# A change to a kernel

A Trainium2 kernel in raw Bass. Each change is traced through the code before it is run; then its result is given, and at the end why.

## The inputs

From the reference program:

~~~python
kernel_name = 'mk_decoder_preln_d4_seqx_r8_3a02b1'
~~~

The reference program's inputs, by name, type and shape:

~~~text
x: float32 [16, 64, 128]
ctx_1024: float32 [16, 64, 128]
mask_Bx1x1xS2_ff0: float32 [16, 1, 1, 64]
L0_attn_w_qkv: float32 [384, 128]
L0_attn_w_proj: float32 [128, 128]
L0_attn_b_proj: float32 [128]
L0_attn_q_gamma: float32 [8]
L0_attn_q_beta: float32 [8]
L0_attn_k_gamma: float32 [8]
L0_attn_k_beta: float32 [8]
L0_xattn_wq: float32 [128, 128]
L0_xattn_wk: float32 [128, 128]
L0_xattn_wv: float32 [128, 128]
L0_xattn_fc_w: float32 [128, 128]
L0_xattn_fc_b: float32 [128]
L0_xattn_rel_table: float32 [511, 16]
L0_ffn_router_weight: float32 [64, 128]
L0_ffn_expert_bias: float32 [64]
L0_ffn_w1: float32 [64, 128, 64]
L0_ffn_w2: float32 [64, 64, 128]
L0_ffn_sw1: float32 [256, 128]
L0_ffn_sw2: float32 [128, 256]
L1_attn_w_qkv: float32 [128, 384]
L1_attn_scale: float32 [16, 1, 1]
L1_attn_w_out: float32 [128, 128]
L1_attn_b_out: float32 [128]
L1_xattn_tgt_bias: float32 [1, 1, 64, 64]
L1_xattn_src_wq: float32 [128, 128]
L1_xattn_src_bq: float32 [128]
L1_xattn_src_wk: float32 [128, 128]
L1_xattn_src_bk: float32 [128]
L1_xattn_src_wv: float32 [128, 128]
L1_xattn_src_bv: float32 [128]
L1_xattn_src_wo: float32 [128, 128]
L1_xattn_src_bo: float32 [128]
L1_xattn_tgt_wq: float32 [128, 128]
L1_xattn_tgt_bq: float32 [128]
L1_xattn_tgt_wk: float32 [128, 128]
L1_xattn_tgt_bk: float32 [128]
L1_xattn_tgt_wv: float32 [128, 128]
L1_xattn_tgt_bv: float32 [128]
L1_xattn_tgt_wo: float32 [128, 128]
L1_xattn_tgt_bo: float32 [128]
L1_xattn_lstm_w: float32 [384, 512]
L1_xattn_lstm_b: float32 [512]
L1_xattn_ffn_w1: float32 [128, 512]
L1_xattn_ffn_b1: float32 [512]
L1_xattn_ffn_w2: float32 [512, 128]
L1_xattn_ffn_b2: float32 [128]
L1_ffn_ln1_g: float32 [128]
L1_ffn_ln1_b: float32 [128]
L1_ffn_Wqkv: float32 [128, 384]
L1_ffn_Wproj: float32 [128, 128]
L1_ffn_ln2_g: float32 [128]
L1_ffn_ln2_b: float32 [128]
L1_ffn_Wgate: float32 [128, 8]
L1_ffn_W1: float32 [8, 128, 512]
L1_ffn_b1: float32 [8, 512]
L1_ffn_W2: float32 [8, 512, 128]
L1_ffn_b2: float32 [8, 128]
L2_attn_W: float32 [128, 128]
L2_attn_b: float32 [128]
L2_xattn_w_q: float32 [128, 128]
L2_xattn_w_k: float32 [128, 128]
L2_xattn_w_v: float32 [128, 128]
L2_xattn_w_o: float32 [128, 128]
L2_ffn_gate_w: float32 [128, 16]
L2_ffn_gate_b: float32 [16]
L2_ffn_ew1: float32 [16, 128, 256]
L2_ffn_ew3: float32 [16, 128, 256]
L2_ffn_ew2: float32 [16, 256, 128]
L2_ffn_sw1: float32 [2, 128, 256]
L2_ffn_sw3: float32 [2, 128, 256]
L2_ffn_sw2: float32 [2, 256, 128]
L3_attn_Wq: float32 [128, 1024]
L3_attn_Wk: float32 [128, 1024]
L3_attn_Wv: float32 [128, 1024]
L3_attn_Wb: float32 [128, 8]
L3_attn_Wa: float32 [128, 8]
L3_attn_A_log: float32 [8]
L3_attn_dt_bias: float32 [8]
L3_attn_Wg: float32 [128, 1024]
L3_attn_o_norm_w: float32 [128]
L3_attn_Wo: float32 [1024, 128]
L3_attn_W_fc: float32 [128, 512]
L3_attn_W_proj: float32 [512, 128]
L3_xattn_Wq: float32 [128, 128]
L3_xattn_bq: float32 [128]
L3_xattn_Wk: float32 [128, 128]
L3_xattn_bk: float32 [128]
L3_xattn_Wv: float32 [128, 128]
L3_xattn_bv: float32 [128]
L3_xattn_Wo: float32 [128, 128]
L3_xattn_bo: float32 [128]
L3_ffn_w_gate: float32 [384, 128]
L3_ffn_w_up: float32 [384, 128]
L3_ffn_w_down: float32 [128, 384]
~~~

## The kernel

This version passes the check below. Parts that the changes do not touch are left out, as marked.

~~~python
from contextlib import ExitStack, contextmanager
import numpy as np
import concourse.bass as bass
from concourse import mybir
ALU = mybir.AluOpType
ACT = mybir.ActivationFunctionType
AX = mybir.AxisListType
F32 = mybir.dt.float32
UINT = mybir.dt.uint32
INT = mybir.dt.int32
BF16 = mybir.dt.bfloat16
P = 128
SEQ = 64
BATCH = 16
TOK = BATCH * SEQ
TILES = TOK // P
# ... lines 17 to 55 left out
    at, out = 0, {}
# ... lines 57 to 104 left out
class Chain:
    def __init__(self, eng, sem, base=0):
        self.eng, self.sem, self.base, self.n = eng, sem, base, 0
    def mark(self, ins):
        ins.then_inc(self.sem, 1)
        self.n += 1
    def join(self):
        self.eng.wait_ge(self.sem, self.base + self.n)
    def step(self, ins):
        self.mark(ins)
        self.join()
def decoder_kernel(nc, d, out, first=0, last=12):
# ... lines 117 to 130 left out
    with ctx:
        PS = ctx.enter_context(nc.psum_tensor("PS", [P, 8, HALF], F32))
# ... lines 133 to 137 left out
        XN = XNR[:, :, 0:P]
        XR = sb("XR", [P, TILES, P])
        HT = sb("HT", [P, TOK])
        CT = sb("CT", [P, TOK])
        QT = sb("QT", [P, TOK])
        KT = sb("KT", [P, TOK])
# ... lines 144 to 150 left out
        mv = sb("mv", [P, TILES, 2])
        rstd = sb("rstd", [P, TILES])
        idle = sb("idle", [P, 1])
# ... lines 154 to 157 left out
        ROOM = sb("ROOM", [P, 4096])
# ... lines 159 to 170 left out
        ident = cst("ident")
# ... lines 172 to 248 left out
        def normalize(src, dst, dstT, eps, gain=None, shift=None, rms=False, counted=False, beside=None):
# ... lines 250 to 287 left out
        def normalize_twice(src, mid, dst, dstT, eps, eps2, gain=None, shift=None, rms=False, load=None):
# ... lines 289 to 351 left out
        def normalize_and_project(q_item, k_item, values, counted):
            with phase("stat", "rooted", "normed", "turned", "copied", "twice", "made", "evac", "vmade", "vevac") as (block, s):
# ... lines 354 to 390 left out
                def _(dve):
# ... lines 392 to 394 left out
                    def evacuate(item, made):
                        dst, _, _, bias, factor = item
# ... lines 397 to 410 left out
        def project(items, values=None):
            with phase("made", "evac", "twice", "vmade", "vevac") as (block, s):
# ... lines 413 to 437 left out
                def evacuate(eng, n):
                    dst, wt, src, bias, factor = items[n]
# ... lines 440 to 443 left out
                def _(dve):
                    for n in range(len(items)):
                        o, i, bias, factor = evacuate(dve, n)
# ... lines 447 to 455 left out
        def token_qk(wq, wk, wv, rotate_norm, factor):
# ... lines 457 to 465 left out
            with phase("made", "copied", "vec", "rooted", "ready", "turned", "evac", "twice", "vmade", "vevac") as (block, s):
# ... lines 467 to 488 left out
                def _(act):
# ... lines 490 to 500 left out
                    for n in range(2):
                        act.wait_ge(s["turned"], TILES * (n + 1))
                        dst = (QT, KT)[n]
# ... lines 504 to 543 left out
        def attend(wo, dst, bias=None, bias_row=None, value_bias=None, fresh=False, load=None):
            LAST = TILES + 2
            with phase("masked", "scored", "vec", "subbed", "exped", "turned", "copied", "mixed", "normed",
# ... lines 547 to 570 left out
                def _(pe):
# ... lines 572 to 623 left out
                    def turn_out(t):
                        pe.wait_ge(s["normed"], t + 1)
                        if t > 0:
                            pe.wait_ge(s["added"], t)
                        pe.transpose(PS[:, 7, P:2 * P], ON[t % 2], ident).then_inc(s["oturned"], 1)
                    def project_out(t):
                        pe.wait_ge(s["ocopied"], t + 1)
                        pe.matmul(PS[:, 7, 0:P], OT[t % 2], wo, start=True, stop=True).then_inc(s["projected"], 1)
# ... lines 632 to 659 left out
                        dve.tensor_tensor(dst[:, t, :], dst[:, t, :], PS[:, 7, 0:P], ALU.add).then_inc(s["added"], 1)
# ... lines 661 to 691 left out
        def lstm_scales(pool, sem):
            gates = lambda a: a.rearrange("p (q g u) -> p q g u", q=4, g=4)
# ... lines 694 to 700 left out
        def turn(src, dstT, scales=None):
            with phase("turned", "copied", "scaled") as (block, s):
                if scales is not None:
                    @block.gpsimd
                    def _(pool):
                        scales(pool, s["scaled"])
                @block.tensor
                def _(pe):
                    busy(pe, 7, 4)
                    for t in range(TILES):
                        pe.transpose(PS[:, t // 4, (t % 4) * P:(t % 4 + 1) * P], src[:, t, :], ident)\
                          .then_inc(s["turned"], 1)
                    busy(pe, 7, 4)
                @block.scalar
                def _(act):
                    for h in range(2):
                        act.wait_ge(s["turned"], 4 * h + 4)
                        act.activation(dstT[:, h * HALF:(h + 1) * HALF], PS[:, h, :], ACT.Copy).then_inc(s["copied"], 1)
                    act.wait_ge(s["copied"], 2)
# ... lines 720 to 915 left out
        def sparse_experts(E, rows, chunks, gated, weights, loaded, table, xs, ys, XS, YS, XT, HID, G, gain, shift, bias, b2,
# ... lines 917 to 921 left out
            first = [f"first{t}" for t in range(TILES)]
            moved_in = [f"moved_in{k}{h}" for k in range(2) for h in range(2)]
            with phase("labelled", "vec", "renamed", "second", "turned", "moved", "made", "acted", "ready", "ymade", "kept",
# ... lines 925 to 928 left out
                per = 2 if gated else 4
# ... lines 930 to 1016 left out
                def _(act):
# ... lines 1018 to 1029 left out
                    for e in range(E):
# ... lines 1031 to 1036 left out
                        else:
                            for i in range(2):
                                act.wait_ge(s["made"], 2 * e + i + 1)
                                for c in range(2):
                                    k = 2 * i + c
                                    act.activation(hid(e, k), up(e, i)[:, c, :], ACT.Gelu,
                                                   bias=bias[:, 4 * e + k:4 * e + k + 1]).then_inc(s["acted"], 1)
# ... lines 1044 to 1092 left out
                            dve.tensor_tensor(half(X), half(X), half(G[k]), ALU.add).then_inc(s["summed"], 1)
# ... lines 1094 to 1115 left out
        def l2_ffn(counted):
# ... lines 1117 to 1123 left out
            def weights(e):
# ... lines 1125 to 1177 left out
        def l2_attn(counted):
# ... lines 1179 to 1185 left out
            with phase("scored", "vec", "exped", "weighed", "mixed") as (block, s):
# ... lines 1187 to 1204 left out
                def _(act):
# ... lines 1206 to 1208 left out
                    act.activation(WW, WW, ACT.Exp).then_inc(s["exped"], 1)
# ... lines 1210 to 1226 left out
        def l0_ffn(counted):
# ... lines 1228 to 1236 left out
            halves = lambda a: a.rearrange("p (a b) -> p a b", a=2)
            UNITS, PAIRS = 8, 4
            def spread(sp, pair):
                for e in range(2):
                    row = gates_dram[2 * pair + e:2 * pair + e + 1, :].broadcast_to([64, TOK])
                    sp.dma_start(GB[pair % 4][64 * e:64 * e + 64, :], row).then_inc(gate_loaded[pair % 4], 16)
# ... lines 1243 to 1254 left out
            def shared_curves(act, made, curved):
                for c in range(2):
                    act.wait_ge(made, c + 1)
                    act.activation(halves(SH[c]), PS[:, 2 + 2 * c:4 + 2 * c, :], ACT.Gelu_apprx_tanh).then_inc(curved, 1)
                act.wait_ge(curved, 2)
            route(HT, w("L0f_router"), 64, 6, "sigmoid", 48, fetch_first, (shared_products, shared_curves))
            with phase("turned_gates", "copied_gates", "stored", "made", "acted", "ready", "ymade",
# ... lines 1262 to 1277 left out
                def _(pe):
# ... lines 1279 to 1308 left out
                    mm.then_inc(s["turned"], 1)
                @block.scalar
                def _(act):
                    act.wait_ge(s["turned_gates"], 1)
                    act.activation(halves(GF), PS[0:64, 4:6, :], ACT.Copy).then_inc(s["copied_gates"], 1)
# ... lines 1314 to 1321 left out
                def _(dve):
# ... lines 1323 to 1327 left out
                    dve.tensor_copy(halves(YT), PS[:, 6:8, :]).then_inc(s["copied"], 1)
                    dve.wait_ge(s["turned"], 1)
                    x = X[:, :, :].rearrange("p (a t) f -> p a (t f)", a=2)
                    dve.tensor_tensor(x, x, PS[:, 0:2, :], ALU.add).then_inc(s["added"], 1)
                    dve.wait_ge(s["added"], 1)
        def l1_xattn(counted):
# ... lines 1334 to 1354 left out
            def quantise_weights(dve, k, sem):
# ... lines 1356 to 1365 left out
                elif k < 6:
                    ins = dve.tensor_tensor(by32(WF)[:, h, :], raw[:, h, :], spread32(IB, h), ALU.mult)
# ... lines 1368 to 1371 left out
                elif k < 10:
                    ins = dve.scalar_tensor_tensor(out=by32(WF)[:, h, :], in0=by32(WF)[:, h, :], scalar=7.0,
                                                   in1=spread32(MB, h), op0=ALU.min, op1=ALU.mult)
                ins.then_inc(sem, 1)
            with phase("gates", "opened", "gfree", "cell", "tanhed", "made", "hidden", "quantised", "wturned",
                       "wcopied") as (block, s):
                @block.tensor
                def _(pe):
                    def inputs(step):
                        bank = PS[:, step % 2, 0:P]
# ... lines 1382 to 1391 left out
                    for step in range(1, SEQ):
# ... lines 1393 to 1396 left out
                        mm.then_inc(s["gates"], 1)
# ... lines 1398 to 1405 left out
                def _(act):
                    for step in range(SEQ):
# ... lines 1408 to 1410 left out
                        else:
                            act.wait_ge(s["gates"], step)
                        act.activation(g[:, 0:P], PS[:, step % 2, 0:P], ACT.Tanh, scale=0.5).then_inc(s["opened"], 1)
                        act.wait_ge(s["cell"], 2 * step + 2)
                        act.activation(TC, G[1 - step % 2][:, P:P + 32], ACT.Tanh, scale=0.5).then_inc(s["tanhed"], 1)
                        if step in (40, 42, 44):
                            a, b = GROUPS9[(step - 40) // 2]
                            act.wait_ge(s["wturned"], b)
                            act.activation(w("L3f_w")[:, a * P:b * P], PS[:, 4 + a // 4, 0:(b - a) * P], ACT.Copy)\
                               .then_inc(s["wcopied"], 1)
                @block.vector
                def _(dve):
# ... lines 1423 to 1442 left out
                    dve.wait_ge(s["wcopied"], 3)
            RR = [BIG[2][:, c * TOK:(c + 1) * TOK] for c in range(4)]
            with phase("made", "evac", "ymade", "based", "added") as (block, s):
                @block.tensor
                def _(pe):
# ... lines 1448 to 1455 left out
                    for t in range(TILES):
                        for c in range(4):
                            mm = pe.matmul(PS[:, 4 + t // 4, (t % 4) * P:(t % 4 + 1) * P], RR[c][:, t * P:(t + 1) * P],
# ... lines 1459 to 1461 left out
                def _(act):
                    for c in range(4):
                        for h in range(2):
                            act.wait_ge(s["made"], 2 * c + h + 1)
                            o = RR[c].rearrange("p (b s) -> p s b", b=BATCH)[:, h * 32:(h + 1) * 32, :]
                            act.activation(o, PS[:, 2 * (c % 2) + h, :].rearrange("p (s b) -> p s b", b=BATCH), ACT.Relu,
                                           scale=0.5, bias=w("c_L1x_b1")[:, c:c + 1]).then_inc(s["evac"], 1)
                @block.gpsimd
                def _(pool):
                    pool.tensor_tensor(X[:, :, :], X[:, :, :],
                                       row("L1x_b2").unsqueeze(1).broadcast_to([P, TILES, P]), ALU.add)\
                        .then_inc(s["based"], 1)
                @block.vector
                def _(dve):
                    dve.wait_ge(s["based"], 1)
                    for h in range(2):
                        dve.wait_ge(s["ymade"], 4 * h + 4)
                        x = X[:, 4 * h:4 * h + 4, :].rearrange("p t f -> p (t f)")
                        dve.tensor_tensor(x, x, PS[:, 4 + h, :], ALU.add).then_inc(s["added"], 1)
                    dve.wait_ge(s["added"], 2)
        EXTRA = sb("EXTRA", [P, 4 * TOK])
        W4 = BIG[3]
        delta_loaded = nc.alloc_semaphore("delta_loaded")
        tiles = lambda a: a.rearrange("p (t f) -> p t f", t=TILES)
        halves = lambda a: a.rearrange("p (a b) -> p a b", a=2)
        half = lambda a, g: a[:, g * HALF:(g + 1) * HALF]
        square = lambda g, t: PS[:, g, (t % 4) * P:(t % 4 + 1) * P]
        each = lambda a: a.unsqueeze(1).broadcast_to([P, TILES, P])
        def delta_heads():
            H, LV = 8, 5
            part = lambda buf, i: buf[:, i * TOK:(i + 1) * TOK]
            SIL = BIG[0][:, :].rearrange("p (t n f) -> p t n f", t=TILES, n=4)
            packed = lambda buf, i: buf[:, i * HALF:(i + 1) * HALF]
            QH, KH = (part(BIG[1], i) for i in range(2))
            DL, DA = packed(BIG[1], 4), packed(BIG[1], 5)
            LL, AT, XX, XXT = (packed(BIG[2], i) for i in range(4))
            OX = part(BIG[2], 2)
            WO, ZZ = (part(EXTRA, i) for i in range(2))
# ... lines 1500 to 1503 left out
            quarter = lambda a, g: a[:, g * 256:(g + 1) * 256]
            corner = lambda g, rows, t: PS[rows, g, (t % 4) * SEQ:(t % 4 + 1) * SEQ]
            SIDES = [slice(b * SEQ, (b + 1) * SEQ) for b in range(PER)]
            level = lambda l: CS[:, C_AT["level"][0] + l * SEQ:C_AT["level"][0] + (l + 1) * SEQ]
            OO = XN[:, :, :]
            small = ROOM[:, :]
            steps = lambda a: a.rearrange("p (t h) -> p t h", t=TILES)
# ... lines 1511 to 1516 stand in the diff
            TABLE_STEPS = 15
            def table_logits(pe, s):
                for t in range(TILES):
                    a = W_AT["L3a_b"][0]
# ... lines 1521 to 1523 left out
            def table_functions(act, s):
                act.wait_ge(s["table_logits"], 1)
                act.activation(LG, PS[:, 0, 0:128].rearrange("p (t n) -> p t n", t=TILES), ACT.Copy)\
                   .then_inc(s["table_act"], 1)
                act.wait_ge(s["table_act"], 1)
                act.activation(BETA, LG[:, :, 0:8], ACT.Sigmoid).then_inc(s["table_act"], 1)
                act.activation(EA, row("L3a_Alog"), ACT.Exp).then_inc(s["table_act"], 1)
                act.wait_ge(s["table_vec"], 2)
                act.activation(E1, NA, ACT.Exp).then_inc(s["table_act"], 1)
                act.wait_ge(s["table_vec"], 3)
                act.activation(SP, U, ACT.Ln).then_inc(s["table_act"], 1)
            def table_decays(dve, s):
                c = Chain(dve, s["table_vec"])
                wide = lambda a: a.unsqueeze(1).broadcast_to([P, TILES, 8])
# ... lines 1538 to 1549 left out
                c.step(dve.tensor_tensor(T1, T1, U, ALU.mult))
                c.step(dve.tensor_scalar(U, U, -1.0, 1.0, ALU.mult, ALU.add))
                c.step(dve.tensor_tensor(SP, SP, U, ALU.mult))
                c.step(dve.tensor_tensor(SP, SP, T1, ALU.add))
# ... lines 1554 to 1566 stand in the diff
                def all_heads(eng, head):
                    for h in range(H):
                        head(h, h < H - 1)
                @block.tensor
                def _(pe):
# ... lines 1572 to 1581 stand in the diff
                                mm = pe.matmul(PS[rows, 6 + n, :], cst(left)[rows, :], right[rows, :], start=True, stop=True)
                            mm.then_inc(s["pairs"], 1)
                    def products(bank, left, right, g):
                        for t in range(4 * g, 4 * g + 4):
                            for rows in SIDES:
                                mm = pe.matmul(corner(bank, rows, t), blocks(left)[rows, t, :], blocks(right)[rows, t, :],
                                               start=True, stop=True)
                        return mm
                    def wide_products(bank, left, right, g):
                        for t in range(4 * g, 4 * g + 4):
                            for rows in SIDES:
                                mm = pe.matmul(square(bank, t)[rows, :], blocks(left)[rows, t, :], right[rows, t, :],
                                               start=True, stop=True)
                        return mm
                    def feature_products(bank, left, right, g):
                        for t in range(4 * g, 4 * g + 4):
                            for b, rows in enumerate(SIDES):
# ... lines 1599 to 1617 stand in the diff
                                for rows in SIDES:
# ... lines 1619 to 1626 stand in the diff
                        for l in range(1, LV):
                            at("masked", l)
                            for g in range(2):
                                if l > 1:
                                    at("t_subbed", 2 * (l - 2) + g + 1)
                                else:
                                    at("xcopied", g + 1)
                                products(g, CC[l], XXT, g).then_inc(s["ymade"], 1)
                            for g in range(2):
# ... lines 1636 to 1644 stand in the diff
                        at("masked", LV)
# ... lines 1646 to 1686 stand in the diff
                        for t in range(first, last):
# ... lines 1688 to 1705 stand in the diff
                        for l in range(1, LV):
# ... lines 1707 to 1712 stand in the diff
                            at("zmade", g + 1)
                            act.activation(half(ZZ, g), PS[:, g, :], ACT.Copy).then_inc(s["zcopied"], 1)
                        for g in range(2):
# ... lines 1716 to 1732 stand in the diff
                    def spread(h):
                        for dst, mask in ((GS, "tri_str"), (GU, "tri_inc")):
                            pool.tensor_tensor(blocks(dst), cst(mask).unsqueeze(1).broadcast_to([P, TILES, SEQ]),
                                               G[:, :, bass.ds(h, 1)].broadcast_to([P, TILES, SEQ]), ALU.mult)\
                                .then_inc(s["spread"], 1)
                    def square_low(h):
                        waits(pool, h)("silued", 4)
                        pool.tensor_tensor(SQ2[:, 0:4], SIL[:, 0:4, 0:2, :], SIL[:, 0:4, 0:2, :], ALU.mult)\
# ... lines 1741 to 1753 stand in the diff
                        at("lower", 2)
# ... lines 1755 to 1813 stand in the diff
                            for g in range(2):
                                n = 2 * (l - 1) + g
                                at("t_corrected", n + 1)
                                if l > 1:
                                    at("t_subbed", n - 1)
                                dve.tensor_tensor(quarter(XXT, g), quarter(XXT, g), PS[:, 4 + g, 0:256], ALU.subtract)\
                                    .then_inc(s["t_subbed"], 1)
                                if l < LV - 1:
                                    at("x_corrected", n + 1)
                                    if l > 1:
                                        at("x_subbed", n - 1)
                                    dve.tensor_tensor(quarter(XX, g), quarter(XX, g), PS[:, 2 + g, 0:256], ALU.subtract)\
                                        .then_inc(s["x_subbed"], 1)
                        for g in range(2):
# ... lines 1828 to 1834 stand in the diff
                                c.mark(dve.bn_stats(stats[:, t, :], square(t // 4, t)))
                        c.join()
                        dve.memset(small[:, 740:741], 0.0)
                        for t in range(TILES):
# ... lines 1839 to 1874 stand in the diff
                sp.dma_start(EXTRA[:, 0:TOK], d["L3a_wo"]).then_inc(delta_loaded, 16)
            normalize_twice(X, XR, XN, HT, 1e-5, 1e-6, rms=True, load=load_delta)
            delta_heads()
            normalize(XR, XN, HT, 1e-6, rms=True)
            RR = [BIG[2][:, c * TOK:(c + 1) * TOK] for c in range(4)]
            with phase("made", "rect", "evac", "ymade", "added") as (block, s):
                @block.tensor
                def _(pe):
# ... lines 1883 to 1890 left out
                    for t in range(TILES):
                        for c in range(4):
                            mm = pe.matmul(square(4 + t // 4, t), RR[c][:, t * P:(t + 1) * P],
# ... lines 1894 to 1896 left out
                def _(act):
                    for c in range(4):
                        act.wait_ge(s["made"], c + 1)
                        act.activation(halves(RR[c]), PS[:, 2 * (c % 2):2 * (c % 2) + 2, :], ACT.Relu).then_inc(s["rect"], 1)
                        act.wait_ge(s["rect"], c + 1)
                        act.activation(RR[c], RR[c], ACT.Square).then_inc(s["evac"], 1)
                @block.vector
                def _(dve):
                    whole = lambda a: a[:, :, :].rearrange("p t f -> p (t f)")
                    dve.tensor_tensor(whole(X), whole(X), whole(XR), ALU.add).then_inc(s["added"], 1)
                    dve.wait_ge(s["added"], 1)
                    for h in range(2):
                        dve.wait_ge(s["ymade"], 4 * h + 4)
                        x = X[:, 4 * h:4 * h + 4, :].rearrange("p t f -> p (t f)")
                        dve.tensor_tensor(x, x, PS[:, 4 + h, :], ALU.add).then_inc(s["added"], 1)
                    dve.wait_ge(s["added"], 3)
        def l3_ffn(counted):
            QMAX = 32767.0
            inv_q = float(np.float32(1.0) / np.float32(QMAX))
# ... lines 1916 to 1918 left out
            def warm(pool, sem):
                pool.memset(SC, 1.0).then_inc(sem, 1)
                pool.wait_ge(sem, 1)
                pool.partition_all_reduce(SC[:, 8:9], SC[:, 0:1], P, bass.bass_isa.ReduceOp.max).then_inc(sem, 1)
# ... lines 1923 to 1933 left out
            with phase("biased", "found", "pooled", "vec", "scale", "qin", "made", "copied", "rounded", "qgate", "signed", "qup",
                       "silu", "prod", "qout", "ymade", "added", "stored") as (block, s):
                @block.sync
                def _(sp):
                    for h in range(2):
                        sp.wait_ge(s["added"], h + 1)
# ... lines 1940 to 1942 left out
                def _(pool):
                    pool.memset(BIAS, MAGIC).then_inc(s["biased"], 1)
                    for k in range(5):
                        n = 1 if k == IN else 3
                        pool.wait_ge(s["found"], (1, 4, 7, 10, 13)[k])
                        pool.partition_all_reduce(SC[:, 4 * k:4 * k + n], SC[:, 4 * k:4 * k + n], P,
                                                  bass.bass_isa.ReduceOp.max).then_inc(s["pooled"], 1)
# ... lines 1950 to 1969 left out
                def _(act):
                    for n in range(3):
                        act.wait_ge(s["made"], n + 1)
                        act.activation(both(part(GT, n)), slot(n), ACT.Copy).then_inc(s["copied"], 1)
                    act.activation(idle[:, :], idle[:, :], ACT.Sigmoid)
                    act.wait_ge(s["biased"], 1)
                    act.wait_ge(s["scale"], GATES + 1)
# ... lines 1977 to 1982 left out
                    act.wait_ge(s["scale"], UPS + 1)
# ... lines 1984 to 1986 left out
                    act.wait_ge(s["scale"], SILU + 1)
                    act.activation(part(GT, 2), part(GT, 2), ACT.Identity, bias=BIAS, scale=inverse(SILU))\
                       .then_inc(s["rounded"], 1)
                    act.wait_ge(s["scale"], OUT + 1)
# ... lines 1991 to 1993 left out
                def _(dve):
# ... lines 1995 to 1998 left out
                    def scale(k):
                        dve.wait_ge(s["pooled"], k + 1)
                        if k != IN:
                            c.step(dve.tensor_reduce(top(k), amax(k), AX.X, ALU.max))
                        m = amax(k)[:, 0:1] if k == IN else top(k)
                        c.step(dve.tensor_scalar(unit(k), m, inv_q, 1e-12, ALU.mult, ALU.max))
                        dve.reciprocal(inverse(k), unit(k)).then_inc(s["scale"], 1)
                        dve.wait_ge(s["scale"], k + 1)
                    def spread(k, dst, src):
                        return dve.tensor_scalar(dst, src, inverse(k), MAGIC, ALU.mult, ALU.add)
# ... lines 2009 to 2054 left out
                    for h in range(2):
                        dve.wait_ge(s["ymade"], h + 1)
                        x = X[:, 4 * h:4 * h + 4, :].rearrange("p t f -> p (t f)")
                        dve.tensor_tensor(x, x, PS[:, 4 + h, :], ALU.add).then_inc(s["added"], 1)
# ... lines 2059 to 2175 left out
~~~

## The check

Each version is built for the chip and then run in the instruction-level simulator with its race detector on. The run must end, and the outputs must be finite and agree with the reference within bounds. A version can fail by a data race, a semaphore race, a deadlock, NaN or inf, wrong values, a read of memory that it has not written, or a refusal by the build. The simulator fills memory that was never written with NaN and refuses most reads of bytes that still belong to an earlier tile.

## Change 1, to the kernel above

~~~diff
--- before.py
+++ after.py
@@ -1511,6 +1511,9 @@
             LG = small[:, 0:128].rearrange("p (t n) -> p t n", t=TILES)
             BETA, G, Z, E1, NA, U, SP, T1 = (steps(small[:, 128 + 64 * i:192 + 64 * i]) for i in range(8))
             RS = small[:, 700:716].rearrange("p (t n) -> p t n", t=TILES)
+            RR, RT = ([small[:, at + 16 * i:at + 16 + 16 * i].rearrange("p (t n) -> p t n", t=TILES) for i in range(2)]
+                      for at in (744, 776))
+            ROW2, ROW1, EPS = small[:, 808:816], small[:, 816:824], small[:, 742:743]
             RO = small[:, 720:728]
             EA = small[:, 730:738]
             SQ2 = small[:, 1024:3072].rearrange("p (t n f) -> p t n f", t=TILES, n=2)
@@ -1554,13 +1557,13 @@
                 c.step(dve.scalar_tensor_tensor(out=SP, in0=Z, scalar=0.0, in1=SP, op0=ALU.max, op1=ALU.add))
                 c.step(dve.scalar_tensor_tensor(out=G, in0=SP, scalar=-1.0, in1=wide(EA), op0=ALU.mult, op1=ALU.mult))
                 assert c.n == TABLE_STEPS
-            per = dict(projected=8, silued=8, squared=1, summed=1, qk_rooted=1, q_scaled=1, k_scaled=1,
+            per = dict(projected=8, silued=8, squared=1, inverted=1, weights=1, qk_rooted=1, scaled=1,
                        spread=2, pairs=2, decayed=2, turned=2, tcopied=2, weighed=2, gram=2, lower=2, level0=2,
                        other=2, xcopied=2, inner=1, attn=1, attn_masked=1, masked=LV, ymade=8, ycopied=8,
                        x_corrected=6, t_corrected=8, x_subbed=6, t_subbed=8, zmade=2, zcopied=2, wmade=2, wcopied=2,
                        vmade=2, delta=2, mixed=2, gated=1, mean_squares=1, o_rooted=1, onormed=2, oturned=2,
                        ocopied=2, out=2, added=2)
-            FRONT, REST = 5, 20
+            gram_bank = lambda h: 4 if h == 0 else 6
             with phase(*per, "vec", "table_logits", "table_act", "table_vec") as (block, s):
                 def waits(eng, h):
                     return lambda name, n: eng.wait_ge(s[name], h * per[name] + n)
@@ -1572,10 +1575,15 @@
                     def project_tile(h, t):
                         if t >= 2:
                             waits(pe, h)("silued", t - 1)
+                        elif h > 0:
+                            waits(pe, h)("decayed", t + 1)
                         pe.matmul(PS[:, 6 + t % 2, :], HT[:, t * P:(t + 1) * P], W4[:, bass.ts(h, HALF)],
                                   start=True, stop=True).then_inc(s["projected"], 1)
                     def pairs(h):
-                        waits(pe, h)("silued", TILES)
+                        if h == 0:
+                            waits(pe, h)("silued", TILES)
+                        else:
+                            waits(pe, h - 1)("attn", 1)
                         for n, (left, right) in enumerate((("tri_inc", GS), ("tri_str", GU))):
                             waits(pe, h)("spread", n + 1)
                             for rows in SIDES:
@@ -1599,19 +1607,42 @@
                                 c = slice(t * P + b * SEQ, t * P + (b + 1) * SEQ)
                                 mm = pe.matmul(corner(bank, rows, t), left[:, c], right[:, c], start=True, stop=True)
                         return mm
-                    def head(h, more):
-                        at = waits(pe, h)
-                        at("k_scaled", 1)
+                    def turn(h):
+                        waits(pe, h)("silued", TILES)
+                        first = 0 if h == 0 else 6
                         for t in range(TILES):
-                            mm = pe.transpose(square(t // 4, t), SIL[:, t, 1, :], ident)
+                            mm = pe.transpose(square(first + t // 4, t), SIL[:, t, 1, :], ident)
                         mm.then_inc(s["turned"], 1)
-                        at("tcopied", 1)
-                        at("q_scaled", 1)
-                        for g in range(2):
-                            feature_products(4 + g, KH, KH, g).then_inc(s["gram"], 1)
+                        if h > 0:
+                            waits(pe, h - 1)("wcopied", 2)
                         for t in range(TILES):
                             mm = pe.transpose(square(2 + t // 4, t), SIL[:, t, 0, :], ident)
                         mm.then_inc(s["turned"], 1)
+                    def gram(h):
+                        waits(pe, h)("tcopied", 1)
+                        for g in range(2):
+                            feature_products(gram_bank(h) + g, KH, KH, g).then_inc(s["gram"], 1)
+                    def turn_out(h):
+                        if h < H - 1:
+                            waits(pe, h + 1)("tcopied", 2)
+                        for g in range(2):
+                            waits(pe, h)("onormed", g + 1)
+                            for t in range(4 * g, 4 * g + 4):
+                                mm = pe.transpose(square(2 + g, t), OO[:, t, :], ident)
+                            mm.then_inc(s["oturned"], 1)
+                    def project_out(h):
+                        for g in range(2):
+                            waits(pe, h)("ocopied", g + 1)
+                            for t in range(4 * g, 4 * g + 4):
+                                mm = pe.matmul(square(4 + g, t), tiles(OX)[:, t, :], WO[:, bass.ts(h, P)],
+                                               start=True, stop=True)
+                            mm.then_inc(s["out"], 1)
+                    def head(h, more):
+                        at = waits(pe, h)
+                        if h > 0:
+                            turn_out(h - 1)
+                        else:
+                            at("tcopied", 1)
                         for g in range(2):
                             at("level0", g + 1)
                             for t in range(4 * g, 4 * g + 4):
@@ -1619,8 +1650,11 @@
                                     mm = pe.matmul(corner(g, rows, t), blocks(XX)[rows, t, :], cst("diag")[rows, :],
                                                    start=True, stop=True)
                             mm.then_inc(s["other"], 1)
+                        if h > 0:
+                            project_out(h - 1)
                         at("decayed", 2)
                         at("tcopied", 2)
+                        at("lower", 2)
                         for g in range(2):
                             mm = feature_products(6 + g, KH, QH, g)
                         mm.then_inc(s["inner"], 1)
@@ -1636,9 +1670,14 @@
                                 at("ycopied", 2 * (l - 1) + g + 1)
                                 if l > 1:
                                     at("x_subbed", 2 * (l - 2) + g + 1)
+                                elif h > 0:
+                                    waits(pe, h - 1)("added", g + 1)
                                 products(4 + g, XX, YY, g).then_inc(s["t_corrected"], 1)
                                 if l < LV - 1:
                                     products(2 + g, YY, XX, g).then_inc(s["x_corrected"], 1)
+                            if l == 2 and more:
+                                pairs(h + 1)
+                        at("scaled", 1)
                         for g in range(2):
                             at("t_subbed", 2 * (LV - 2) + g + 1)
                             wide_products(g, XXT, SIL[:, :, 2, :], g).then_inc(s["zmade"], 1)
@@ -1646,41 +1685,32 @@
                         for g in range(2):
                             products(2 + g, CC[LV], XXT, g).then_inc(s["wmade"], 1)
                         if more:
-                            at("attn", 1)
-                            for t in range(3):
+                            for t in range(4):
                                 project_tile(h + 1, t)
                         for g in range(2):
                             at("zcopied", g + 1)
                             at("wcopied", g + 1)
                             wide_products(4 + g, WW, tiles(ZZ), g).then_inc(s["vmade"], 1)
                         if more:
-                            project_tile(h + 1, 3)
-                            project_tile(h + 1, 4)
+                            for t in range(4, TILES):
+                                project_tile(h + 1, t)
                         at("attn_masked", 1)
                         for g in range(2):
                             at("delta", g + 1)
                             wide_products(g, AT, tiles(ZZ), g).then_inc(s["mixed"], 1)
                         if more:
-                            for t in range(5, TILES):
-                                project_tile(h + 1, t)
-                            pairs(h + 1)
-                        for g in range(2):
-                            at("onormed", g + 1)
-                            for t in range(4 * g, 4 * g + 4):
-                                mm = pe.transpose(square(2 + g, t), OO[:, t, :], ident)
-                            mm.then_inc(s["oturned"], 1)
-                        for g in range(2):
-                            at("ocopied", g + 1)
-                            for t in range(4 * g, 4 * g + 4):
-                                mm = pe.matmul(square(4 + g, t), tiles(OX)[:, t, :], WO[:, bass.ts(h, P)],
-                                               start=True, stop=True)
-                            mm.then_inc(s["out"], 1)
+                            turn(h + 1)
+                            gram(h + 1)
                     table_logits(pe, s)
                     pe.wait_ge(delta_loaded, 32)
                     for t in range(TILES):
                         project_tile(0, t)
+                    turn(0)
+                    gram(0)
                     pairs(0)
                     all_heads(pe, head)
+                    turn_out(H - 1)
+                    project_out(H - 1)
                 @block.scalar
                 def _(act):
                     def silu(h, first, last):
@@ -1688,18 +1718,20 @@
                             waits(act, h)("projected", t + 1)
                             act.activation(BIG[0][:, t * HALF:(t + 1) * HALF], PS[:, 6 + t % 2, :], ACT.Silu)\
                                 .then_inc(s["silued"], 1)
-                    def root_and_decay(h):
-                        waits(act, h)("summed", 1)
-                        act.activation(RS, RS, ACT.Sqrt).then_inc(s["qk_rooted"], 1)
+                    def decays(h):
                         for n, decay in enumerate((DL, DA)):
                             waits(act, h)("pairs", n + 1)
                             act.activation(decay, PS[:, 6 + n, :], ACT.Exp).then_inc(s["decayed"], 1)
+                    def root_norms(h):
+                        waits(act, h)("inverted", 1)
+                        act.activation(RT[h % 2], RR[h % 2], ACT.Sqrt).then_inc(s["qk_rooted"], 1)
+                    def copy_turned(h):
+                        first = 0 if h == 0 else 6
+                        for n, (dst, bank) in enumerate(((KH, first), (QH, 2))):
+                            waits(act, h)("turned", n + 1)
+                            act.activation(halves(dst), PS[:, bank:bank + 2, :], ACT.Copy).then_inc(s["tcopied"], 1)
                     def head(h, more):
                         at = waits(act, h)
-                        at("turned", 1)
-                        act.activation(halves(KH), PS[:, 0:2, :], ACT.Copy).then_inc(s["tcopied"], 1)
-                        at("turned", 2)
-                        act.activation(halves(QH), PS[:, 2:4, :], ACT.Copy).then_inc(s["tcopied"], 1)
                         for g in range(2):
                             at("other", g + 1)
                             act.activation(quarter(XXT, g), PS[:, g, 0:256], ACT.Copy).then_inc(s["xcopied"], 1)
@@ -1707,6 +1739,10 @@
                             for g in range(2):
                                 at("ymade", 2 * (l - 1) + g + 1)
                                 act.activation(quarter(YY, g), PS[:, g, 0:256], ACT.Copy).then_inc(s["ycopied"], 1)
+                            if l == 2 and more:
+                                act.activation(idle[:, :], idle[:, :], ACT.Exp)
+                            if l == 3 and more:
+                                decays(h + 1)
                         if more:
                             act.activation(idle[:, :], idle[:, :], ACT.Silu)
                         for g in range(2):
@@ -1716,17 +1752,21 @@
                             at("wmade", g + 1)
                             act.activation(quarter(WW, g), PS[:, 2 + g, 0:256], ACT.Copy).then_inc(s["wcopied"], 1)
                         if more:
+                            at("gated", 1)
                             silu(h + 1, 0, TILES)
+                            copy_turned(h + 1)
                         at("mean_squares", 1)
-                        act.activation(RO, RO, ACT.Sqrt).then_inc(s["o_rooted"], 1)
+                        act.activation(RO, RO, ACT.Sqrt, bias=EPS, scale=1.0 / P).then_inc(s["o_rooted"], 1)
+                        if more:
+                            root_norms(h + 1)
                         for g in range(2):
                             at("oturned", g + 1)
                             act.activation(half(OX, g), PS[:, 2 + g, :], ACT.Copy).then_inc(s["ocopied"], 1)
-                        if more:
-                            root_and_decay(h + 1)
                     table_functions(act, s)
                     silu(0, 0, TILES)
-                    root_and_decay(0)
+                    copy_turned(0)
+                    decays(0)
+                    root_norms(0)
                     all_heads(act, head)
                 @block.gpsimd
                 def _(pool):
@@ -1741,13 +1781,16 @@
                             .then_inc(s["squared"], 1)
                     def gates(h):
                         waits(pool, h)("silued", TILES)
+                        if h > 0:
+                            waits(pool, h - 1)("onormed", 2)
                         pool.tensor_tensor(tiles(GW), SIL[:, :, 3, :], each(row("L3a_norm")), ALU.mult)\
                             .then_inc(s["gated"], 1)
                     def head(h, more):
                         at = waits(pool, h)
                         at("decayed", 1)
+                        at("weights", 1)
                         for g in range(2):
-                            b = BETA[:, 4 * g:4 * g + 4, bass.ds(h, 1)].broadcast_to([P, 4, SEQ])
+                            b = ROW2[:, 4 * g:4 * g + 4].unsqueeze(2).broadcast_to([P, 4, SEQ])
                             pool.tensor_tensor(blocks(DL)[:, 4 * g:4 * g + 4, :], blocks(DL)[:, 4 * g:4 * g + 4, :], b,
                                                ALU.mult).then_inc(s["weighed"], 1)
                         all_tiles = lambda m: m.unsqueeze(1).broadcast_to([P, TILES, SEQ])
@@ -1755,59 +1798,65 @@
                         for l in range(1, LV + 1):
                             pool.tensor_tensor(blocks(CC[l]), blocks(LL), all_tiles(level(l)), ALU.mult)\
                                 .then_inc(s["masked"], 1)
-                            if l == 2:
+                            if l == 3:
+                                if more:
+                                    at("pairs", 2)
+                                    spread(h + 1)
                                 at("attn", 1)
                                 pool.tensor_tensor(blocks(AT), blocks(AT), all_tiles(cst("tri_inc")), ALU.mult)\
                                     .then_inc(s["attn_masked"], 1)
+                        gates(h)
                         if more:
-                            spread(h + 1)
                             square_low(h + 1)
-                            at("onormed", 2)
-                            gates(h + 1)
                     pool.wait_ge(s["table_vec"], TABLE_STEPS)
                     spread(0)
                     square_low(0)
-                    gates(0)
                     all_heads(pool, head)
                 @block.vector
                 def _(dve):
                     col = lambda a: a.broadcast_to([P, TILES, P])
-                    beta = lambda h: col(BETA[:, :, bass.ds(h, 1)])
+                    c = Chain(dve, s["vec"])
                     def square_high(h):
                         waits(dve, h)("silued", TILES)
-                        return dve.tensor_tensor(SQ2[:, 4:8], SIL[:, 4:8, 0:2, :], SIL[:, 4:8, 0:2, :], ALU.mult)
-                    def sum_low(h, c):
+                        c.mark(dve.tensor_tensor(SQ2[:, 4:8], SIL[:, 4:8, 0:2, :], SIL[:, 4:8, 0:2, :], ALU.mult))
+                    def sum_low(h):
                         waits(dve, h)("squared", 1)
                         c.mark(dve.tensor_reduce(RS[:, 0:4, :], SQ2[:, 0:4], AX.X, ALU.add))
-                    def scale(h, c):
-                        at = waits(dve, h)
+                    def row_weights(h):
+                        c.join()
                         c.step(dve.tensor_reduce(RS[:, 4:8, :], SQ2[:, 4:8], AX.X, ALU.add))
-                        dve.tensor_scalar(RS, RS, 1e-6, None, ALU.add).then_inc(s["summed"], 1)
-                        at("qk_rooted", 1)
-                        c.step(dve.reciprocal(RS, RS))
-                        dve.tensor_tensor(SIL[:, :, 1, :], SIL[:, :, 1, :], col(RS[:, :, 1:2]), ALU.mult)\
-                            .then_inc(s["k_scaled"], 1)
-                    def scale_q(h, c):
-                        dve.scalar_tensor_tensor(out=SIL[:, :, 0, :], in0=SIL[:, :, 0, :], scalar=float(P) ** -0.5,
-                                                 in1=col(RS[:, :, 0:1]), op0=ALU.mult, op1=ALU.mult)\
-                            .then_inc(s["q_scaled"], 1)
-                        c.mark(dve.tensor_tensor(SIL[:, :, 2, :], SIL[:, :, 2, :], beta(h), ALU.mult))
+                        c.step(dve.tensor_scalar(RS, RS, 1e-6, None, ALU.add))
+                        dve.reciprocal(RR[h % 2], RS).then_inc(s["inverted"], 1)
+                        waits(dve, h)("inverted", 1)
+                        dve.tensor_tensor(ROW2, BETA[:, :, h], RR[h % 2][:, :, 1], ALU.mult).then_inc(s["weights"], 1)
+                    def scale_values(h):
+                        waits(dve, h)("qk_rooted", 1)
+                        c.step(dve.tensor_tensor(ROW1, BETA[:, :, h], RT[h % 2][:, :, 1], ALU.mult))
+                        dve.tensor_tensor(SIL[:, :, 2, :], SIL[:, :, 2, :], col(ROW1.unsqueeze(2)), ALU.mult)\
+                            .then_inc(s["scaled"], 1)
+                    def add_out(h):
+                        for g in range(2):
+                            waits(dve, h)("out", g + 1)
+                            x = XR[:, 4 * g:4 * g + 4, :].rearrange("p t f -> p (t f)")
+                            dve.tensor_tensor(x, x, PS[:, 4 + g, :], ALU.add).then_inc(s["added"], 1)
                     def head(h, more):
                         at = waits(dve, h)
-                        c = Chain(dve, s["vec"], h * (FRONT + REST) + FRONT)
                         for g in range(2):
                             at("gram", g + 1)
                             at("weighed", g + 1)
-                            dve.tensor_tensor(quarter(LL, g), PS[:, 4 + g, 0:256], quarter(DL, g), ALU.mult)\
+                            dve.tensor_tensor(quarter(LL, g), PS[:, gram_bank(h) + g, 0:256], quarter(DL, g), ALU.mult)\
                                 .then_inc(s["lower"], 1)
                             at("lower", g + 1)
                             quad = lambda m: m.unsqueeze(1).broadcast_to([P, 4, SEQ])
                             four = lambda m: quarter(m, g).rearrange("p (t f) -> p t f", t=4)
                             c.step(dve.tensor_tensor(four(XX), four(LL), quad(level(0)), ALU.mult))
                             dve.tensor_tensor(four(XX), quad(cst("diag")), four(XX), ALU.subtract).then_inc(s["level0"], 1)
+                        if h > 0:
+                            add_out(h - 1)
                         at("inner", 1)
                         dve.tensor_tensor(AT.rearrange("p (g f) -> p g f", g=2), PS[:, 6:8, 0:256],
                                           DA.rearrange("p (g f) -> p g f", g=2), ALU.mult).then_inc(s["attn"], 1)
+                        scale_values(h)
                         at("level0", 2)
                         at("xcopied", 2)
                         for l in range(1, LV):
@@ -1828,7 +1877,8 @@
                             at("vmade", g + 1)
                             dve.tensor_tensor(half(ZZ, g), half(ZZ, g), PS[:, 4 + g, :], ALU.subtract).then_inc(s["delta"], 1)
                         if more:
-                            sum_low(h + 1, c)
+                            sum_low(h + 1)
+                            square_high(h + 1)
                         for g in range(2):
                             at("mixed", g + 1)
                             for t in range(4 * g, 4 * g + 4):
@@ -1839,36 +1889,28 @@
                             c.mark(dve.bn_aggr(mv[:, t, :], stats[:, t, :]))
                         c.join()
                         c.step(dve.tensor_tensor(RO, mv[:, :, 0], mv[:, :, 0], ALU.mult))
-                        dve.scalar_tensor_tensor(out=RO, in0=mv[:, :, 1], scalar=1e-6, in1=RO,
-                                                 op0=ALU.add, op1=ALU.add).then_inc(s["mean_squares"], 1)
+                        c.step(dve.tensor_tensor(RO, mv[:, :, 1], RO, ALU.add))
+                        dve.tensor_tensor(RO, RO, RR[h % 2][:, :, 0], ALU.mult).then_inc(s["mean_squares"], 1)
                         if more:
-                            c.mark(square_high(h + 1))
+                            row_weights(h + 1)
                         at("o_rooted", 1)
                         c.step(dve.reciprocal(RO, RO))
+                        c.step(dve.scalar_tensor_tensor(out=RO, in0=RO, scalar=float(P) ** -0.5, in1=RT[h % 2][:, :, 0],
+                                                        op0=ALU.mult, op1=ALU.mult))
                         at("gated", 1)
                         for g in range(2):
                             for t in range(4 * g, 4 * g + 4):
                                 ins = dve.scalar_tensor_tensor(out=OO[:, t, :], in0=square(g, t), scalar=RO[:, t:t + 1],
                                                                in1=tiles(GW)[:, t, :], op0=ALU.mult, op1=ALU.mult)
                             ins.then_inc(s["onormed"], 1)
-                        if more:
-                            scale(h + 1, c)
-                        for g in range(2):
-                            at("out", g + 1)
-                            x = XR[:, 4 * g:4 * g + 4, :].rearrange("p t f -> p (t f)")
-                            dve.tensor_tensor(x, x, PS[:, 4 + g, :], ALU.add).then_inc(s["added"], 1)
-                        at("added", 2)
-                        if more:
-                            scale_q(h + 1, c)
-                        assert c.n == REST + (FRONT if more else 0)
+                    dve.memset(EPS, 1e-6)
                     table_decays(dve, s)
-                    c = Chain(dve, s["vec"])
-                    sum_low(0, c)
-                    c.step(square_high(0))
-                    scale(0, c)
-                    scale_q(0, c)
-                    assert c.n == FRONT
+                    sum_low(0)
+                    square_high(0)
+                    row_weights(0)
                     all_heads(dve, head)
+                    add_out(H - 1)
+                    waits(dve, H - 1)("added", 2)
         def l3_attn(counted):
             def load_delta(sp):
                 sp.dma_start(W4[:, :], d["L3a_w"]).then_inc(delta_loaded, 16)
~~~

### Trace

1. The diff, in order.
- New views in `small`: `RR` 744:776, `RT` 776:808, `ROW2` 808:816, `ROW1` 816:824, `EPS` 742.
- `per` loses `summed`, `k_scaled`, `q_scaled` and gains `inverted`, `weights`, `scaled`. `gram_bank` is 4 for head 0, else 6.
- PE: `project_tile` and `pairs` get new waits. `turn`, `gram`, `turn_out` and `project_out` are split out, and the last two move into the next head. `pairs(h+1)` moves to l == 2.
- ACT: `decays(h+1)` at l == 3, `copy_turned(h+1)` after silu, Sqrt with bias and scale, then `root_norms(h+1)`.
- Pool: `weighed` uses `ROW2`, `spread(h+1)` is at l == 3, and `gates(h)` follows the masks.
- DVE: row weights replace scaling of K and Q; V is scaled in the head; `add_out(h-1)` moves; one Chain spans all heads.

2. Space and first writes. `RS` ends at 716, `RO` spans 720:728, `EA` spans 730:738, and the old memset uses column 740. Both `RR` copies are 744:760 and 760:776, both `RT` copies 776:792 and 792:808. `ROW1` ends at 824 and `SQ2` starts at 1024, so no printed view overlaps. `EPS` is written by `dve.memset(EPS, 1e-6)` before the first `mean_squares` increment, and ACT waits on that. `RR` is written before `inverted`, and `RT` by ACT before `qk_rooted`. Lines 1500 to 1503, which place `GS`, `GU`, `GW`, `YY`, `WW` and `CC`, are left out.

3. Does the algebra survive? Let r = 1/|k|. With delta' = r·delta, the recurrence becomes delta' = beta·r·v − beta·r²·(k·k)·decay·delta'. `ROW2` = BETA·RR[:, :, 1] is beta·r², `ROW1` = BETA·RT is beta·r. The true output is P^-0.5·rq·o'. Its mean square is rq²·ms/P, which is `RO*RR[...,0]` under `scale=1.0 / P`, plus `EPS`. The Trainium skill's ScalarE page gives func(scale·in + bias), so the root is right. RO then becomes P^-0.5·RT/root, as needed. Index 0 is q and index 1 is k in both `SIL` and `RS`.

4. Banks 6 and 7, transition 0 to 1. `inner(0)` writes both; DVE's `attn` reads them. `pairs(1)` waits `attn` ≥ 1, then writes 6 and 7; ACT decays them (`decayed` 3, 4). `project_tile(1, 0)` waits `decayed` ≥ 2+1 for bank 6, tile 1 waits ≥ 4 for bank 7, and tile 2 waits `silued` ≥ 9. `turn(1)` waits `silued` ≥ 16 and puts K in 6 and 7. `gram(1)` waits `tcopied` ≥ 3, then overwrites. `inner(1)` now waits `lower` ≥ 4, after DVE has read the gram. A middle head has the same chain, and head 7 has no successor. No two engines meet in a bank.

5. Banks 2 and 3. `wmade(h)` is copied out; `turn(h+1)` waits `wcopied` 2 before placing Q. `turn_out(h)` waits `tcopied` 2 of h+1. `project_out(h)` waits both `ocopied`, so `x_corrected` at l = 1 in h+1 finds them free. For h = 7 no Q copy exists, and `wcopied` was met before `vmade`.

6. Banks 4 and 5. Could `project_out(h)` hit `vmade(h)` unread? `turn_out` waited `onormed(h)`, which DVE issues after `delta(h)`. The next writer, `t_corrected` at l = 1, waits `added` g+1 of the previous head. In head 0, gram sits in 4 and 5, and the new `at("lower", 2)` closes it. Banks 0 and 1: `other(h+1)` follows both `onormed(h)` waits, so the mixed values are read first. In head 0, `turn(0)` waits `silued` 8, which ACT reaches after it reads the logits in bank 0.

7. SIL reuse. ACT's silu(h+1) overwrites all of `BIG[0]`. V is read by `zmade`, met before `zcopied`. The gate slot is read by `gates(h)`, met by `at("gated", 1)`. Pool's square_low(h) comes before gates(h) on its queue. DVE's square_high(h) comes before `scaled(h)`, which PE waits for before `zmade`. K and Q are transposed earlier on PE. Every reader is ordered.

8. Buffers reused sooner. `DL` and `DA` take head h+1 at l == 3 after `pairs(h+1)`, which needed `attn(h)`, after `lower(h)`. `GS` and `GU` are rewritten after pool's `at("pairs", 2)`. `GW` waits `onormed` of h−1. `KH` and `QH` are rewritten only after `turn(h+1)`, behind `inner(h)` on PE. `LL`, `XX` and `CC` in h+1 hang on `gram(h+1)`, after PE's last product from `XX` and `CC` in h and its wait for the last mask, Pool's last read of `LL`. `OX` and `OO` are rewritten after the project and turn that read them.

9. DVE hazards on itself. The VectorE page warns that a same-engine read after write needs a wait. `row_weights` joins both squares and sums, steps RS twice, and waits `inverted` before reading RR. `ROW1` is stepped before its use. RO is stepped through its square, add, reciprocal and factor, and the product's consumer is ACT. XR lost its per-head `added` wait on DVE; but PE waits `added` before `t_corrected`, which DVE then waits for, so consecutive updates are ordered. `RR[h % 2]` keeps head h while h+1 fills the other copy; h−1's root was met through `qk_rooted`. `ROW2` is rewritten after DVE itself waited `weighed`.

10. Is there a cycle? In head h, PE at l == 2 needs `spread(h+1)`; pool issues it after its third mask and needs only the old pairs. ACT's `decays(h+1)` follows its l = 3 copies; PE has done pairs first. ACT's silu needs `gated(h)`; pool needs `attn(h)` and `onormed(h-1)`, both past. PE's tile 2 needs silu 1, behind ACT's z and w copies, whose products PE already issued. DVE waits `silued` 8 of h+1 only after both deltas; PE projects tile 7 before it needs delta. ACT's `copy_turned(h+1)` waits `turn(h+1)`, behind `mixed(h)`, needing only delta and `attn_masked`. Then come the root, `onormed(h)`, PE's `turn_out(h)`, ACT's `ocopied`. DVE's level 0 of h+1 precedes its wait for `out(h)`, so PE's `other` is fed. No loop appears.

11. Counts. `turned` 2, `gram` 2, `out` 2, `spread` 2, `inverted`, `weights` and `scaled` 1 each match `per` for every head. The tail gives `oturned`, `ocopied`, `out` and `added` 16 each; the last `added` is awaited. The single chain starts at zero on `vec`, and only DVE increments it there. The new operands are SBUF for pool, and no DVE instruction takes two PSUM inputs.

12. The riskiest new accesses are the transposes and grams of head h+1 in banks 6 and 7; `silued` 8, `tcopied` 1 and the added `at("lower", 2)` close them. What remains is possible aliasing in the lines left out. No fault is established, so the version should pass.

Verdict before the run: it passes the check (chance of passing: 87 in 100).

### Result

The version produced NaN or inf.

~~~text
NonfiniteError: dt.float32@idle_set:[[1, 128], [1, 1]]_acted has 128 nonfinite elements, 100%
~~~

## Trying a fix

The message names `idle`, a [P, 1] tile, and all 128 of its elements. The change adds `act.activation(idle[:, :], idle[:, :], ACT.Exp)` at l == 2, which reads its own result again in each of the seven heads with a successor. The `ACT.Silu` between two of them hardly lowers a large value. From 0 the exponentials are about 1, 2.1, 6.3 and 560; the fifth passes the fp32 limit, an exponent near 88.7. From 1 the fourth does. A very negative start goes to 0 and also overflows within seven heads. The start value stands in a left-out line, but none of these escapes. This repair is to keep the feedback bounded and still run Exp on that tile. A scale of -1.0 does so at this one call; the printed Silu and Sigmoid calls on `idle` do not grow it.

~~~diff
--- before.py
+++ after.py
@@ -1741,5 +1741,5 @@
                                 act.activation(quarter(YY, g), PS[:, g, 0:256], ACT.Copy).then_inc(s["ycopied"], 1)
                             if l == 2 and more:
-                                act.activation(idle[:, :], idle[:, :], ACT.Exp)
+                                act.activation(idle[:, :], idle[:, :], ACT.Exp, scale=-1.0)
                             if l == 3 and more:
                                 decays(h + 1)
~~~

After one round `idle` is positive, so exp(-idle) is at most 1 and Silu keeps it positive and below 1; the pair settles near 0.4. Only a start below about -88 could overflow, which is unlikely. No count, wait or tile changes, and no printed result uses `idle`. The remaining risk is a fault in the later heads or the tail that the early stop hid, or wrong values from the moved scaling. Chance of passing: 88 in 100.

The patched version passed the check.

The run confirms that bounding the feedback is enough and that nothing else in the change fails this check; a chip was not tried. The start value stands in a left-out line and stays unread. The patch cures the fault: the feedback is bounded, Exp still runs at `l == 2`, and no wait or part of the change is given up. Reading the unchanging `EPS` as the input would also bound it, untested.

## Why change 1 failed

The rule comes from the check: NaN or inf in an activation's result fails a version even in scratch that no printed result uses. Before the change the printed delta loop applied only Silu to this tile, which never enlarges a magnitude. No printed result uses `idle`, and the Trainium skill's page on ScalarE activation tables gives infinities ordinary special results, so the fault likely concerns only the checker; no chip run shows it.

The trace in hindsight. Step 1 is where it went wrong: its ACT line lists `decays(h+1)` at l == 3 but omits the idle Exp two lines above. No later step returned to it. Steps 2 to 11 treated ordering, banks, space, algebra and counts. Step 12 named banks 6 and 7 as the riskiest access, and it was wrong that only possible aliasing in the lines left out remained: the deciding instruction is printed in the diff. Values carried from head to head by a throwaway instruction were never computed, though the printed operands show that its output is its next input.

Step 2's ordering of `EPS` was not the fault: `dve.memset(EPS, 1e-6)` has no increment of its own, but it stands ahead of many DVE instructions and waits before the first `mean_squares` increment. The patched version keeps that line, and the race detector accepted it.

To carry over. When a change adds a dummy activation to bring in a table, check whether it works in place inside a loop, and iterate its value over every trip: repeated Exp overflows within a few heads, and this checker inspects scratch too.
